# A change to a kernel

A Trainium2 kernel in raw Bass. Each change is traced through the code before it is run; then its result is given, and at the end why.

## The inputs

The reference program's inputs, by name, type and shape:

~~~text
x: float32 [8, 128, 256]
fside_S2_0: float32 [128]
ctx_2048: float32 [8, 128, 256]
L0_attn_Wq: float32 [256, 256]
L0_attn_Wk: float32 [256, 64]
L0_attn_Wv: float32 [256, 64]
L0_attn_Wo: float32 [256, 256]
L0_xattn_k: float32 [16, 256]
L0_ffn_w1: float32 [1024, 256]
L0_ffn_w2: float32 [1024, 256]
L0_ffn_w3: float32 [256, 1024]
~~~

## The kernel

This version passes the check below. Parts that the changes do not touch are left out, as marked.

~~~python
import concourse.bass as bass
import concourse.mybir as mybir
from contextlib import ExitStack
F32 = mybir.dt.float32
BF16 = mybir.dt.bfloat16
F16 = mybir.dt.float16
I8 = mybir.dt.int8
ALU = mybir.AluOpType
ACT = mybir.ActivationFunctionType
AX = mybir.AxisListType
P = 128
B = 8
C = 256
CK = C // P
NH, NKV, HD = 16, 4, 16
GRP = NH // NKV
QKW = (NH + NKV) * HD
QKVW = QKW + NKV * HD
PARTS = 6
NMR = 32
HP = P // 2
AUG = 7
STK = PARTS * HD + AUG
VC = 32
NV = 5
NRING = 4
NRAW = 4
HH = NH // 2
G, NI = 16, 8
U = 4
HB = B // 2
ROUNDS = 2 * G
NPAIR = ROUNDS // 2
SHARES = 4
NSLOT = 4
FF = 1024
FK = FF // P
QG = 64
QB = 127.0
LN_EPS = 1e-5
Q_EPS = 1e-5
X_LIFT, H_LIFT = 11, 8
T_COS, T_SIN, T_ID, T_MASK, T_AUG, T_SEL = 0, QKW, 2 * QKW, 2 * QKW + P, 2 * QKW + 2 * P, 2 * QKW + 2 * P + (NH + NKV) * AUG
T_END = T_SEL + HH
def at_step(stage, b, *which):
    if 0 <= b < B:
        stage(b, *which)
STATS_GROUPS = (slice(0, 1), slice(1, 2), slice(2, 4), slice(4, 6), slice(6, B))
def stats_group(b):
    return [n for n, seqs in enumerate(STATS_GROUPS) if seqs.start <= b < seqs.stop][0]
def decoder_layer(nc, x, x_t, ctx_g, skip, filt, wqkv, wo, w1t, w2t, w3t, table, out):
    with ExitStack() as stack:
        def sb(name, shape, dt=F32):
            return stack.enter_context(nc.sbuf_tensor(name, shape, dt))
        sems = {}
        def sem(name):
            if name not in sems:
                sems[name] = stack.enter_context(nc.semaphore(name))
            return sems[name]
# ... lines 60 to 112 left out
        sw = sb("sw", [P, 3])
        NX, NF = C // QG, FF // QG
# ... lines 115 to 134 left out
        hq = kv[:, :, :, :, :].rearrange("p (u v) m j i -> p u (v m j i)", u=2)
        ham = sb("ham", [P, 2, NF])
        hrc = sb("hrc", [P, 2, NF])
        hsc = sb("hsc", [P, 2, NF])
        hinv_up = sb("hinv_up", [P, 2])
        hinv = sb("hinv", [P, 2])
        htop = sb("htop", [P, 2])
        hrel = sb("hrel", [P, 2, NF])
        hout = sb("hout", [P, B])
# ... lines 144 to 146 left out
        hi8 = sb("hi8", [P, 2, FF], I8)
        hhi = sb("hhi", [P, 2, FK, P], F16)
        hlo = sb("hlo", [P, 2, FK, P], F16)
# ... lines 150 to 153 left out
        ring = stack.enter_context(nc.psum_tensor("ring", [P, NRING, 512], F32))
        duo = stack.enter_context(nc.psum_tensor("pq_pproj", [P, 2, 512], F32))
        pt = stack.enter_context(nc.psum_tensor("pt", [P, 512], F32))
        pacc = stack.enter_context(nc.psum_tensor("pacc", [P, 512], F32))
# ... lines 158 to 160 left out
        def qT(b):
            return turned[b % 3][:, 0:NH, :]
        def kT(b):
            return turned[b % 3][:, NH:, :]
        def turn_count(b):
            return 16 * ((b - 2) // 3 + 1)
        def split(t, n):
            return t.rearrange("p (g e) -> p g e", g=n)
        def repeat(t):
            return t[:, :].rearrange("p (o k) -> p o k", o=1).broadcast_to([P, GRP, P])
        def pair_bank(pair):
            return (pproj[:, :], duo[:, 0, :])[pair % 2]
        def hidden_banks(b):
            return (ring[:, 2, :], ring[:, 3, :]) if b == B - 1 else (duo[:, 0, :], pproj[:, :])
        def qkv_bank(b):
            return pacc if b in (1, 3, 5) else pproj
        def gate_banks(b):
            return duo if b == 0 else ring[:, 2:4, :]
        def down_bank(b):
            return pt if b == B - 2 else pacc
        def over(t, n):
            return t.rearrange("p (g o) -> p g o", o=1).broadcast_to([P, t.shape[1], n])
        @block.sync
        def _(sp):
            def load_turned(n, seqs):
                sp.dma_start(xT[:, :, seqs, :].rearrange("p k b t -> p k (b t)"),
                             x_t[:, seqs.start * P:seqs.stop * P].rearrange("(k p) n -> p k n", p=P)).then_inc(sem(f"xT_in{n}"), 16)
            sp.dma_start(wqkv_s[:, :, :], wqkv.rearrange("(k p) n -> p k n", p=P)).then_inc(sem("wqkv_in"), 16)
            sp.dma_start(xs[:, 0, :], x[0, :, :]).then_inc(sem("x_in0"), 16)
            load_turned(0, slice(0, 2))
            sp.dma_start(xs[:, 1, :], x[1, :, :]).then_inc(sem("x_in1"), 16)
            load_turned(1, slice(2, 4))
            sp.dma_start(xs[:, 2:4, :], x[2:4, :, :].rearrange("b p c -> p b c")).then_inc(sem("x_in2"), 16)
            load_turned(2, slice(4, B))
            sp.dma_start(xs[:, 4:B, :], x[4:B, :, :].rearrange("b p c -> p b c")).then_inc(sem("x_in3"), 16)
            sp.dma_start(wo_s[:, :, :], wo.rearrange("(k p) n -> p k n", p=P)).then_inc(sem("wo_in"), 16)
            sp.dma_start(skip_b[:, :], skip.rearrange("(o d) -> o d", o=1).broadcast_to([P, P])).then_inc(sem("skip_in"), 16)
            for half in range(2):
                sp.dma_start(cT[:, half, :, :, :].rearrange("p g m i -> p (g m i)"), ctx_g[:, half, :])\
                    .then_inc(sem(f"ctx_in{half}"), 16)
            for name, w, dst in (("w1_in", w1t, w1f), ("w2_in", w2t, w2f), ("w3_in", w3t, w3f)):
                sp.dma_start(dst[:, :, :], w.rearrange("(k p) n -> p k n", p=P)).then_inc(sem(name), 16)
            for u in range(U):
                sp.dma_start(toep[:, u, :], filt[u, :, :]).then_inc(sem(f"toep_in{u}"), 16)
            sp.wait_ge(sem("pads_ready"), 2)
            for b in range(2, B):
                sp.wait_ge(sem("k_hi_ready"), 2 * (b + 1))
                sp.wait_ge(sem("k_mid_ready"), b + 1)
                sp.wait_ge(sem("low_ready"), 2 * (b + 1))
                if b >= 3:
                    sp.wait_ge(sem("scoresT_ps"), 2 * (b - 2))
                sp.dma_start(turned[b % 3], qk[b % 2][:, :, :].rearrange("p h c -> p (h c)"), transpose=True)\
                    .then_inc(sem(f"qkT_in{b % 3}"), 16)
            for t in range(U, ROUNDS):
                sp.wait_ge(sem("conv_done"), t - U + 1)
                sp.dma_start(toep[:, t % U, :], filt[t % G, :, :]).then_inc(sem(f"toep_in{t % U}"), 16)
            for b in range(B):
                sp.wait_ge(sem("out_ready"), b + 1)
                sp.dma_start(out[b, :, :], res[:, b % 2, :]).then_inc(sem(f"out_stored{b % 2}"), 16)
            for u in range(2):
                sp.wait_ge(sem(f"out_stored{u}"), 16 * B // 2)
        @block.tensor
        def _(pe):
            mm, tr = nc.tensor.matmul, nc.tensor.transpose
            def weight_means():
                pe.wait_ge(sem("mean_c_ready"), 1)
                pe.wait_ge(sem("wqkv_in"), 16)
                for k in range(CK):
                    last = mm(ring[:, 0, 0:QKVW], mean_c[:, :], wqkv_s[:, k, :], start=(k == 0), stop=(k == CK - 1))
                last.then_inc(sem("wmean_ps"), 1)
            owner = []
            def pt_owner(name, value):
                owner[:] = [(name, value)]
            def pt_free(e):
                for name, value in owner:
                    e.wait_ge(sem(name), value)
            def qkv(b):
                if b in (0, 2, 4):
                    pe.wait_ge(sem(f"xT_in{b // 2}"), 16)
                if b == 0:
                    pe.wait_ge(sem("wqkv_ready"), 1)
                if b >= 2:
                    pe.wait_ge(sem("raw_ready"), b if b == B - 1 else b - 1)
                for k in range(CK):
                    last = mm(qkv_bank(b)[:, 0:QKVW], xT[:, k, b, :], wqkv_s[:, k, :], start=(k == 0), stop=(k == CK - 1))
                last.then_inc(sem("qkv_ps"), 1)
# ... lines 247 to 259 left out
            def t_k(b):
                u = b % 2
                pt_free(pe)
                for g in range(NKV):
                    last = tr(pt_bf[0:STK, g * P:(g + 1) * P], qk[u][:, NH + g, 0:STK], ident_bf[:, :])
                last.then_inc(sem("kT_ps"), 1)
                pt_owner("kT_ready", b + 1)
            def block_masks(r, weights, moving):
                for turn in range(2):
                    for n in range(2):
                        side = slice(n * HP, n * HP + HP)
                        bank = ring[side, 2 * r + (turn + n) % 2, :].rearrange("p (i k) -> p i k", i=GRP)
                        last = mm(bank[:, :, side], weights[side, side],
                                  moving[side, side].rearrange("p (o k) -> p o k", o=1).broadcast_to([HP, GRP, HP]),
                                  start=False, stop=True, tile_position=(n * HP, n * HP), skip_group_check=True)
                return last
# ... lines 276 to 294 left out
            def t_m(b, r):
                u = b % 2
                pe.wait_ge(sem("nm_ready"), 4 * b + 2 * (r + 1))
                pt_free(pe)
                tr(pt_bf[:, 0:P], nm_parts[:, u, r, :], ident_bf[:, :]).then_inc(sem("nmT_ps"), 1)
                pt_owner("nmT_ready", 2 * b + r + 1)
# ... lines 301 to 327 left out
            def t_p(b):
                pe.wait_ge(sem("pv_ready"), b + 1)
                if b == 0:
                    pe.wait_ge(sem("qT_ready1"), 2)
                else:
                    pe.wait_ge(sem("at_ready"), b)
                for i in range(GRP):
                    last = tr(duo[:, 0, i * P:(i + 1) * P], pv[:, b % 2, i, :], ident)
                last.then_inc(sem("pvT_ps"), 1)
            def t_a(b):
                u = b % 2
                pe.wait_ge(sem("at_ready"), b + 1)
                for k in range(CK):
                    last = tr(pacc[:, k * P:(k + 1) * P], at[:, u, k * P:(k + 1) * P], ident)
                last.then_inc(sem("atT_ps"), 1)
            def project(b):
                u = b % 2
                pe.wait_ge(sem("atT_ready"), b + 1)
                if b == 0:
                    pe.wait_ge(sem("wo_in"), 16)
                for k in range(CK):
                    last = mm(pacc[:, 0:C], atT[:, u, k, :], wo_s[:, k, :], start=(k == 0), stop=(k == CK - 1))
                last.then_inc(sem("proj_ps"), 1)
            def t_v(b):
                u = b % 2
                pe.wait_ge(sem("vn_ready"), b + 1)
                pt_free(pe)
                for k in range(CK):
                    last = tr(pt[:, k * P:(k + 1) * P], vn[:, u, k * P:(k + 1) * P], ident)
                last.then_inc(sem("vT_ps"), 1)
                pt_owner("vT_ready", b + 1)
# ... lines 359 to 371 left out
            def keep_warm(bank, n):
                for _ in range(n):
                    mm(bank, blank[:, 0:P], blank[:, :], start=True, stop=True)
# ... lines 375 to 443 left out
            def scale_means():
                pe.wait_ge(sem("asum_ready"), 3)
                pe.wait_ge(sem("ones_ready"), 1)
                pe.wait_ge(sem("x2_ready"), B)
                mm(pacc[:, 0:3], mean_ones[:, :], asum[:, :], start=True, stop=True).then_inc(sem("sw_ps"), 1)
            def t_xq(b):
                pe.wait_ge(sem("xq_ready"), b // 2 + 1)
                if b == 0:
                    pe.wait_ge(sem("vT_ready"), B)
                pt_free(pe)
                for k in range(CK):
                    last = mm(pt[:, k * P:(k + 1) * P], xq[:, b, k * P:(k + 1) * P], ident, is_transpose=True,
                              start=(k == 0), stop=(k == CK - 1))
                last.then_inc(sem("xqT_ps"), 1)
            def less_xhi(b):
                u = b % 2
                pe.wait_ge(sem("xhi_ready"), b + 1)
                mm(pt[:, 0:C], neg_ident_bf[:, :], xhi[:, u, :, :].rearrange("p k t -> p (k t)"), start=False, stop=True,
                   skip_group_check=True)\
                    .then_inc(sem("xlo_ps"), 1)
                pt_owner("xlo_ready", b + 1)
            def up(b, m):
                u = b % 2
                pe.wait_ge(sem("xlo_ready"), b + 1)
                if b == 0:
                    pe.wait_ge(sem("signs_ready"), 3)
                    if m == 0:
                        pe.wait_ge(sem("x3_ready"), 2)
                    else:
                        pe.wait_ge(sem("z_ready"), NPAIR - 1)
                elif b == 1 and m == 0:
                    pe.wait_ge(sem("z_ready"), NPAIR + 1)
                else:
                    pe.wait_ge(sem(("gate_ready", "hid_ready")[m]), b)
                w = (w1s, w2s)[m]
                for f in range(2):
                    n = 0
                    for part in (xhi, xlo):
                        for k in range(CK):
                            last = mm((gate_banks(b), ring)[m][:, f, :], part[:, u, k, :], w[:, k, f * 512:(f + 1) * 512],
                                      start=(n == 0), stop=(n == 2 * CK - 1))
                            n += 1
                last.then_inc(sem(("gate_ps", "up_ps")[m]), 1)
            def t_h(b):
                u = b % 2
                pe.wait_ge(sem("hq_ready"), b + 1)
                if b == B - 1:
                    pe.wait_ge(sem("gate_ready"), B)
                elif b >= 1:
                    pe.wait_ge(sem("hlo_ready"), 2 * b)
                else:
                    pe.wait_ge(sem("x3_ready"), B // 2)
                for k in range(FK):
                    bank = hidden_banks(b)[k // 4]
                    last = mm(bank[:, (k % 4) * P:(k % 4 + 1) * P], hq[:, u, k * P:(k + 1) * P], ident,
                              is_transpose=True, start=(k % 4 == 0), stop=(k % 4 == 3))
                    if k % 4 == 3:
                        last.then_inc(sem("hT_ps"), 1)
            def less_hhi(b):
                u = b % 2
                for j in range(2):
                    pe.wait_ge(sem("hhi_ready"), 2 * b + j + 1)
                    mm(hidden_banks(b)[j], neg_ident_bf[:, :], hhi[:, u, 4 * j:4 * j + 4, :].rearrange("p k t -> p (k t)"),
                       start=False, stop=True, skip_group_check=True).then_inc(sem("hlo_ps"), 1)
            def down(b):
                u = b % 2
                if b == B - 2:
                    pe.wait_ge(sem("xlo_ready"), B)
                elif b >= 1:
                    pe.wait_ge(sem("out_ready"), min(b, B - 2))
                for k in range(FK):
                    mm(down_bank(b)[:, 0:C], hhi[:, u, k, :], w3s[:, k, :], start=(k == 0), stop=False)
            def down_low(b):
                u = b % 2
                for k in range(FK):
                    if k % 4 == 0:
                        pe.wait_ge(sem("hlo_ready"), 2 * b + k // 4 + 1)
                    last = mm(down_bank(b)[:, 0:C], hlo[:, u, k, :], w3s[:, k, :], start=False, stop=(k == FK - 1))
                last.then_inc(sem("down_ps"), 1)
            pe.wait_ge(sem("neg_ready"), 1)
            for t in range(10, ROUNDS):
                conv(t)
                if t == G + 7:
                    scale_means()
                if t in (G + 4, G + 5):
                    t_o(2 * (t - G - 4))
                    t_o(2 * (t - G - 4) + 1)
            t_xq(0)
            less_xhi(0)
            pe.wait_ge(sem("sw_ready"), 2)
            for s in range(B + 2):
                at_step(up, s, 0)
                at_step(t_h, s - 2)
                at_step(up, s, 1)
                if s == 0:
# ... lines 539 to 546 left out
        def _(act):
            copy = nc.scalar.copy
            act.dma_start(tab[:, :], table).then_inc(sem("table_in"), 16)
            def e_qkv(b):
                u = b % 2
                act.wait_ge(sem("qkv_ps"), b + 1)
                if b >= NRAW:
                    act.wait_ge(sem("rot_ready"), b - NRAW + 1)
                    act.wait_ge(sem("vaug_ready"), b - NRAW + 1)
                act.wait_ge(sem("rs1_ready"), stats_group(b) + 1)
                nc.scalar.activation(raw[:, b % NRAW, :], qkv_bank(b)[:, 0:QKVW], ACT.Copy, scale=rs1[:, b:b + 1])\
                    .then_inc(sem("raw_ready"), 1)
            def hi_parts(b):
# ... lines 560 to 564 left out
                if b >= 4:
                    act.wait_ge(sem(f"qkT_in{(b - 2) % 3}"), turn_count(b - 2))
                q = split(rot[:, u, 0:NH * HD], NH)
                k = split(rot[:, u, NH * HD:QKW], NKV)
                dst = qk[u][:, 0:NH, 0:3 * HD].rearrange("p h (s d) -> p h s d", s=3)
                copy(dst, q.rearrange("p h (o d) -> p h o d", o=1).broadcast_to([P, NH, 3, HD])).then_inc(sem("hi_ready"), 1)
# ... lines 571 to 574 left out
            def mids(b):
                u = b % 2
                act.wait_ge(sem("rest_ready"), b + 1)
                q = split(rest[:, u, 0:NH * HD], NH)
                k = split(rest[:, u, NH * HD:QKW], NKV)
                dst = qk[u][:, 0:NH, 3 * HD:5 * HD].rearrange("p h (s d) -> p h s d", s=2)
                copy(dst, q.rearrange("p h (o d) -> p h o d", o=1).broadcast_to([P, NH, 2, HD]))\
                    .then_inc(sem("mid_ready"), 1)
                kd = qk[u][:, NH:NH + NKV, :]
                copy(kd[:, :, HD:2 * HD], k).then_inc(sem("mid_ready"), 1)
                copy(kd[:, :, 4 * HD:5 * HD], k).then_inc(sem("k_mid_ready"), 1)
            def e_k(b):
                u = b % 2
                act.wait_ge(sem("kT_ps"), b + 1)
                if b >= 2:
                    act.wait_ge(sem("scoresT_ps"), 2 * (b - 1))
                copy(kT(b)[0:STK, :, :].rearrange("p g t -> p (g t)"), pt_bf[0:STK, 0:NKV * P]).then_inc(sem("kT_ready"), 1)
            def e_m(b, r):
                u = b % 2
                act.wait_ge(sem("nmT_ps"), 2 * b + r + 1)
                if b >= 2:
                    act.wait_ge(sem("scoresT_ps"), 2 * (b - 2) + r + 1)
                copy(nmT[:, u, r, :], pt_bf[:, 0:P]).then_inc(sem("nmT_ready"), 1)
            def exps(b, r):
                u = b % 2
                act.wait_ge(sem("scoresT_ps"), 2 * b + r + 1)
                if b >= 2:
                    act.wait_ge(sem("values_ps"), b - 1)
                src = ring[:, 2 * r:2 * r + 2, :].rearrange("p g t -> p (g t)")
                nc.scalar.activation(pT[:, u, 8 * r:8 * r + 8, :].rearrange("p h t -> p (h t)"), src, ACT.Exp)\
                    .then_inc(sem("exp_done"), 1)
            def e_pv(b):
                act.wait_ge(sem("values_ps"), b + 1)
                if b >= 2:
                    act.wait_ge(sem("pvT_ps"), b - 1)
                copy(pv[:, b % 2, :, :].rearrange("p i t -> p (i t)"), pacc[:, :]).then_inc(sem("pv_ready"), 1)
            def e_a(b):
                u = b % 2
                act.wait_ge(sem("atT_ps"), b + 1)
                if b >= 2:
                    act.wait_ge(sem("proj_ps"), b - 1)
                copy(atT[:, u, :, :].rearrange("p k t -> p (k t)"), pacc[:, 0:C]).then_inc(sem("atT_ready"), 1)
            def e_v(b):
                act.wait_ge(sem("vT_ps"), b + 1)
                copy(vT[:, b // HB, :, b % HB::HB, :].rearrange("p g k i -> p k g i"),
                     pt[:, 0:C].rearrange("p (k g i) -> p k g i", k=CK, g=G)).then_inc(sem("vT_ready"), 1)
# ... lines 621 to 624 left out
            copy(mask_bf[:, :], tab[:, T_MASK:T_MASK + P]).then_inc(sem("consts_ready"), 1)
            copy(sel_bf[:, :, :], over(tab[:, T_SEL:T_SEL + HH], P)).then_inc(sem("consts_ready"), 1)
            e_qkv(0)
            e_qkv(1)
# ... lines 629 to 668 left out
            def e_xq(b):
                u = b % 2
                act.wait_ge(sem("xqT_ps"), b + 1)
                if b >= 2:
                    act.wait_ge(sem("up_ps"), b - 1)
                copy(xhi[:, u, :, :].rearrange("p k t -> p (k t)"), pt[:, 0:C]).then_inc(sem("xhi_ready"), 1)
            def silu(b):
                u = b % 2
                act.wait_ge(sem("gate_ps"), b + 1)
                if b == 0:
                    act.wait_ge(sem("sw_ready"), 2)
                if b >= 2:
                    act.wait_ge(sem("hid_ready"), b - 1)
                nc.scalar.activation(gate[:, u, :], gate_banks(b)[:, 0:2, :].rearrange("p g t -> p (g t)"), ACT.Silu,
                                     scale=sw[:, 0:1]).then_inc(sem("gate_ready"), 1)
            def round_h(b):
                u = b % 2
                act.wait_ge(sem("hscaled"), b + 1)
                if b >= 2:
                    act.wait_ge(sem("hq_ready"), b - 1)
                copy(hi8[:, u, :], hv[:, u, :]).then_inc(sem("hround_ready"), 1)
            def e_h(b, j):
                u = b % 2
                act.wait_ge(sem("hT_ps"), 2 * b + j + 1)
                if b >= 2:
                    act.wait_ge(sem("down_ps"), b - 1)
                src = hidden_banks(b)[j]
                copy(hhi[:, u, 4 * j:4 * j + 4, :].rearrange("p k t -> p (k t)"), src).then_inc(sem("hhi_ready"), 1)
            def low_x(b):
                u = b % 2
                act.wait_ge(sem("xlo_ps"), b + 1)
                copy(xlo[:, u, :, :].rearrange("p k t -> p (k t)"), pt[:, 0:C]).then_inc(sem("xlo_ready"), 1)
            def low_h(b, j):
                u = b % 2
                act.wait_ge(sem("hlo_ps"), 2 * b + j + 1)
                src = hidden_banks(b)[j]
                copy(hlo[:, u, 4 * j:4 * j + 4, :].rearrange("p k t -> p (k t)"), src).then_inc(sem("hlo_ready"), 1)
            def norm3(b):
                act.wait_ge(sem("nb3_ready"), b // HB + 1)
                nc.scalar.activation(x3n[:, b, :], xs[:, b, :], ACT.Identity, bias=nb3[:, b:b + 1], scale=rs3[:, b:b + 1])\
                    .then_inc(sem("x3n_ready"), 1)
            for b in range(HB):
                norm3(b)
            e_xq(0)
            low_x(0)
            for s in range(B + 2):
                at_step(silu, s)
                at_step(e_h, s - 2, 0)
                at_step(e_h, s - 2, 1)
                if s > 1 and s < B:
                    at_step(round_h, s - 1)
                at_step(e_xq, s + 1)
                at_step(low_h, s - 2, 0)
                at_step(low_h, s - 2, 1)
                at_step(low_x, s + 1)
                if s == 1:
                    round_h(0)
                if s in (2, 3):
                    norm3(2 * s)
                    norm3(2 * s + 1)
        @block.vector
        def _(v):
            V = nc.vector
            tt, ts = V.tensor_tensor, V.tensor_scalar
            def wait(name, value):
                v.wait_ge(sem(name), value)
            def stats1(b):
                wait(f"x_in{min(b, 2)}", 16)
                V.bn_stats(st1[:, b, :], xs[:, b, :]).then_inc(sem("st1_ready"), 1)
                wait("st1_ready", b + 1)
                V.bn_aggr(mv1[:, b, :], st1[:, b, :]).then_inc(sem("mv1_ready"), 1)
                wait("mv1_ready", b + 1)
                ts(ve1[:, b:b + 1], mv1[:, b, 1:2], LN_EPS, None, ALU.add).then_inc(sem("ve1_ready"), 1)
            def stats1_of(*seqs):
                wait("x_in2" if seqs[0] < 4 else "x_in3", 16)
                for b in seqs:
                    V.bn_stats(st1[:, b, :], xs[:, b, :]).then_inc(sem("st1_ready"), 1)
            def moments1(n):
                seqs = STATS_GROUPS[n]
                for b in range(seqs.start, seqs.stop):
                    wait("st1_ready", b + 1)
                    V.bn_aggr(mv1[:, b, :], st1[:, b, :]).then_inc(sem("mv1_ready"), 1)
                wait("mv1_ready", seqs.stop)
                ts(ve1[:, seqs], mv1[:, seqs, 1], LN_EPS, None, ALU.add).then_inc(sem("ve1_ready"), 1)
            def centre_weights():
                wait("wmean_ps", 1)
                tt(wqkv_s[:, :, :], wqkv_s[:, :, :],
                   ring[:, 0, 0:QKVW].rearrange("p (o n) -> p o n", o=1).broadcast_to([P, CK, QKVW]), ALU.subtract)\
                    .then_inc(sem("wqkv_ready"), 1)
            def first_cosines(b):
                wait("raw_ready", b + 1)
                if b:
                    wait("rot_ready", b)
                tt(rot_a[:, :], raw[:, b, 0:QKW], tab[:, T_COS:T_COS + QKW], ALU.mult).then_inc(sem("first_cos"), 1)
            def rope(b):
                u = b % 2
                if b < 2:
                    wait("first_cos", b + 1)
                else:
                    wait("cos_terms", b - 1)
                wait("sin_terms", 2 * (b + 1))
                if b >= 2:
                    wait("hi_ready", 2 * (b - 1))
                    wait("k_hi_ready", 2 * (b - 1))
                tt(rot[:, u, :], rot_a[:, :], rot_b[:, :], ALU.add).then_inc(sem("rot_ready"), 1)
            def rests(b):
                u = b % 2
                wait("hi_ready", 2 * (b + 1))
                tt(split(rest[:, u, :], NH + NKV), split(rot[:, u, :], NH + NKV), qk[u][:, :, 0:HD], ALU.subtract)\
                    .then_inc(sem("rest_ready"), 1)
            def lows(b):
                u = b % 2
                wait("mid_ready", 2 * (b + 1))
                r = split(rest[:, u, :], NH + NKV)
                tt(qk[u][:, 0:NH, 5 * HD:6 * HD], r[:, 0:NH, :], qk[u][:, 0:NH, 3 * HD:4 * HD], ALU.subtract)\
                    .then_inc(sem("low_ready"), 1)
                tt(qk[u][:, NH:NH + NKV, 2 * HD:3 * HD], r[:, NH:NH + NKV, :], qk[u][:, NH:NH + NKV, HD:2 * HD],
                   ALU.subtract).then_inc(sem("low_ready"), 1)
            def e_q(b, r):
                u = b % 2
                wait("qT_ps", 2 * b + r + 1)
                if b >= 2:
                    wait("scoresT_ps", 2 * (b - 1))
                V.tensor_copy(qT(b)[0:STK, 8 * r:8 * r + 8, :].rearrange("p h t -> p (h t)"), pq[0:STK, :])\
                    .then_inc(sem(f"qT_ready{r}"), 1)
            def maxima(b, r):
# ... lines 795 to 799 left out
                V.tensor_reduce(nmax[:, u, heads],
                                ring[:, 2 * r:2 * r + 2, :].rearrange("p g (i k) -> p (g i) k", i=GRP),
                                AX.X, ALU.max, negate=True).then_inc(sem("max_done"), 1)
                wait("max_done", 2 * b + r + 1)
                if b >= 2:
# ... lines 805 to 808 left out
                found = split(nmax[:, u, heads], 2)
                V.tensor_copy(groups[:, :, 0:GRP], found).then_inc(sem("nm_ready"), 1)
                wait("nm_ready", 4 * b + 2 * r + 1)
                tt(groups[:, :, GRP:2 * GRP], found, groups[:, :, 0:GRP], ALU.subtract).then_inc(sem("nm_ready"), 1)
            def normalise(b):
                u = b % 2
# ... lines 815 to 824 left out
            def residual2(b):
                u = b % 2
                wait("proj_ps", b + 1)
                tt(xs[:, b, :], pacc[:, 0:C], xs[:, b, :], ALU.add).then_inc(sem("x2_ready"), 1)
            def moments2(b):
                u = b % 2
                wait("x2_ready", b + 1)
                V.bn_stats(st2[:, u, :], xs[:, b, :]).then_inc(sem("st2_ready"), 1)
                wait("st2_ready", b + 1)
                V.bn_aggr(mv2[:, u, :], st2[:, u, :]).then_inc(sem("mv2_ready"), 1)
                wait("mv2_ready", b + 1)
                ts(ve2[:, u:u + 1], mv2[:, u, 1:2], LN_EPS, None, ALU.add).then_inc(sem("ve2_ready"), 1)
            def norm2(b):
                u = b % 2
                wait("rs2_ready", b + 1)
                if b >= 2:
                    wait("vT_ps", b - 1)
                ts(vn[:, u, :], xs[:, b, :], mv2[:, u, 0:1], rs2[:, u:u + 1], ALU.subtract, ALU.mult)\
                    .then_inc(sem("vn_ready"), 1)
            def skip_sums(half):
                wait("skv_ready", (half + 1) * HB)
                V.tensor_reduce(wsk[:, half, :, :], skc[:, half, :, :].rearrange("p m (g i) -> p m g i", i=NI),
                                AX.X, ALU.add).then_inc(sem("wsk_ready"), 1)
            def gate_and_sum(t, rounds=2):
                half, g = t // G, slice(t % G, t % G + rounds)
                n = rounds * CK * HB
                slot = t % NSLOT
                done = t // 2 + 1 + (t == ROUNDS - 1)
                wait("conv_done", t + rounds)
                zt = z[:, slot * CK * HB:slot * CK * HB + n, :, :]
                y = ring[:, slot:slot + rounds, :].rearrange("p r (m j i) -> p (r m) j i", j=NI, i=NI)
                ci = cT[:, half, g, :, :].rearrange("p g m (o i) -> p (g m) o i", o=1).broadcast_to([P, n, NI, NI])
                tt(zt, y, ci, ALU.mult).then_inc(sem("z_ready"), 1)
                wait("z_ready", done)
                chans = slice(g.start * NI, g.stop * NI)
                V.tensor_reduce(oT[:, half, :, chans].rearrange("p m (r j) -> p r m j", r=rounds),
                                zt.rearrange("p (r m) j i -> p r m j i", r=rounds), AX.X, ALU.add)\
                    .then_inc(sem("oT_ready"), 1)
# ... lines 863 to 892 left out
            for s in range(1, B):
# ... lines 894 to 901 left out
                at_step(rope, s + 3)
            ts(neg_ident_bf[:, :], ident, -1.0, None, ALU.mult).then_inc(sem("neg_ready"), 1)
            moments2(B - 3)
            normalise(B - 2)
# ... lines 906 to 919 left out
            def scale_factors():
                wait("sw_ps", 1)
                ts(sw[:, 0:2], pacc[:, 0:2], 2.0 ** -X_LIFT, None, ALU.mult).then_inc(sem("sw_ready"), 1)
                ts(sw[:, 2:3], pacc[:, 2:3], 2.0 ** -H_LIFT, None, ALU.mult).then_inc(sem("sw_ready"), 1)
            def residual3(pair):
                wait("conv_ps", 2 * (pair + 1))
                both = xs[:, 2 * pair:2 * pair + 2, :].rearrange("p b c -> p (b c)")
                tt(both, pair_bank(pair), both, ALU.add).then_inc(sem("x3_ready"), 1)
                wait("x3_ready", pair + 1)
                for b in (2 * pair, 2 * pair + 1):
                    V.bn_stats(st3[:, b, :], xs[:, b, :]).then_inc(sem("st3_ready"), 1)
            def moments3(half):
                for b in range(half * HB, half * HB + HB):
                    wait("st3_ready", b + 1)
                    V.bn_aggr(mv3[:, b, :], st3[:, b, :]).then_inc(sem("mv3_ready"), 1)
            def scales_x(pair):
                seqs = slice(2 * pair, 2 * pair + 2)
                def groups(t):
                    return t[:, seqs, :].rearrange("p b c -> p (b c)")
                wait("x3n_ready", seqs.stop)
                V.tensor_reduce(groups(xam), split(groups(x3n), 2 * NX), AX.X, ALU.max, apply_absolute_value=True)\
                    .then_inc(sem("x_amax"), 1)
                wait("x_amax", pair + 1)
                ts(groups(xsc), groups(xam), Q_EPS, 1.0 / QB, ALU.max, ALU.mult).then_inc(sem("x_sc"), 1)
                wait("x_sc", pair + 1)
                V.reciprocal(groups(xrc), groups(xsc)).then_inc(sem("x_rc"), 1)
                ts(groups(xsc_up), groups(xsc), 2.0 ** X_LIFT, None, ALU.mult).then_inc(sem("xsc_up_ready"), 1)
                wait("x_rc", pair + 1)
                tt(split(groups(xv), 2 * NX), split(groups(x3n), 2 * NX), over(groups(xrc), QG), ALU.mult)\
                    .then_inc(sem("xscaled"), 1)
            def dequant_x(pair):
                seqs = slice(2 * pair, 2 * pair + 2)
                def groups(t):
                    return t[:, seqs, :].rearrange("p b c -> p (b c)")
                wait("xscaled", pair + 1)
                wait("xsc_up_ready", pair + 1)
                V.scalar_tensor_tensor(split(groups(xq), 2 * NX), split(groups(xv), 2 * NX), -QB, over(groups(xsc_up), QG),
                                       ALU.max, ALU.mult).then_inc(sem("xq_ready"), 1)
            def scales(am, rc, sc, src, groups, name, b, eps):
                u = b % 2
                V.tensor_reduce(am[:, u, :], split(src[:, u, :], groups), AX.X, ALU.max, apply_absolute_value=True)\
                    .then_inc(sem(name + "_amax"), 1)
                wait(name + "_amax", b + 1)
                ts(sc[:, u, :], am[:, u, :], eps, 1.0 / QB, ALU.max, ALU.mult).then_inc(sem(name + "_sc"), 1)
                wait(name + "_sc", b + 1)
                V.reciprocal(rc[:, u, :], sc[:, u, :]).then_inc(sem(name + "_rc"), 1)
            def hidden(b):
                u = b % 2
                wait("up_ps", b + 1)
                wait("gate_ready", b + 1)
                if b >= 2:
                    wait("hscaled", b - 1)
                V.scalar_tensor_tensor(hid[:, u, :], ring[:, 0:2, :].rearrange("p g t -> p (g t)"), sw[:, 1:2],
                                       gate[:, u, :], ALU.mult, ALU.mult).then_inc(sem("hid_ready"), 1)
            def scales_h(b):
                u = b % 2
                wait("hid_ready", b + 1)
                scales(ham, hrc, hsc, hid, NF, "h", b, Q_EPS)
                V.tensor_reduce(htop[:, u:u + 1], hsc[:, u, :], AX.X, ALU.max).then_inc(sem("htop_ready"), 1)
                wait("h_rc", b + 1)
                V.tensor_reduce(hinv[:, u:u + 1], hrc[:, u, :], AX.X, ALU.min).then_inc(sem("hinv_ready"), 1)
            def scale_last():
                u = (B - 1) % 2
                wait("h_rc", B)
                tt(split(hi8[:, u, :], NF), split(hid[:, u, :], NF), over(hrc[:, u, :], QG), ALU.mult)\
                    .then_inc(sem("last_round"), 1)
            def dequant_h(b):
                u = b % 2
                if b == B - 1:
                    wait("last_round", 1)
                else:
                    wait("hround_ready", b + 1)
                wait("hrel_ready", b + 1)
                if b >= 2:
                    wait("hT_ps", 2 * (b - 1))
                V.scalar_tensor_tensor(split(hq[:, u, :], NF), split(hi8[:, u, :], NF), -QB, over(hrel[:, u, :], QG),
                                       ALU.max, ALU.mult).then_inc(sem("hq_ready"), 1)
            def result(b):
                u = b % 2
                wait("down_ps", b + 1)
                wait("hout_ready", b + 1)
                if b >= 2:
                    wait(f"out_stored{u}", 16 * (b // 2))
                V.scalar_tensor_tensor(res[:, u, :], down_bank(b)[:, 0:C], hout[:, b:b + 1], xs[:, b, :], ALU.mult, ALU.add)\
                    .then_inc(sem("out_ready"), 1)
            skip_sums(1)
            for t in range(14, ROUNDS - 2, 2):
                gate_and_sum(t)
                if t in (G + 2, G + 4):
                    residual3((t - G - 2) // 2)
                if t == G + 4:
                    moments3(0)
                if t == G + 6:
                    scale_factors()
                if t == G + 8:
                    scales_x(0)
                if t == G + 10:
                    dequant_x(0)
            gate_and_sum(ROUNDS - 2, 1)
            gate_and_sum(ROUNDS - 1, 1)
            for s in range(B + 3):
                if s != B:
                    at_step(result, s - 3)
                if s == HB:
                    scales_x(3)
                    dequant_x(3)
                at_step(hidden, s)
                if s == 1:
                    residual3(3)
                at_step(dequant_h, s - 1)
                if s == B:
                    result(s - 3)
                at_step(scales_h, s)
                if s == 0:
                    scales_x(1)
                    dequant_x(1)
                    residual3(2)
                if s == 1:
                    moments3(1)
                if s == 2:
                    scales_x(2)
                    dequant_x(2)
                if s == B - 1:
                    scale_last()
        @block.gpsimd
        def _(gp):
            Q = nc.gpsimd
            Q.memset(mean_c[:, :], 1.0 / C).then_inc(sem("mean_c_ready"), 1)
            Q.memset(half_neg[:, :], -0.5).then_inc(sem("half_ready"), 1)
            Q.memset(nm_parts[:, :, :, :], 1.0).then_inc(sem("nm_filled"), 1)
            Q.memset(ln_eps[:, :], LN_EPS).then_inc(sem("eps_ready"), 1)
            Q.memset(zero[:, :], 0.0).then_inc(sem("eps_ready"), 1)
            Q.memset(h_lift[:, :], 2.0 ** H_LIFT).then_inc(sem("eps_ready"), 1)
            Q.memset(mean_ones[:, :], 1.0 / (C * FF)).then_inc(sem("ones_ready"), 1)
            Q.memset(vaug[:, :, :, :], 0.0).then_inc(sem("vaug_ones"), 1)
            gp.wait_ge(sem("vaug_ones"), 1)
            Q.memset(vaug[:, :, :, HD:HD + 1], 1.0).then_inc(sem("vaug_ones"), 1)
            gp.wait_ge(sem("half_ready"), 1)
            def rsqrt1(n):
                gp.wait_ge(sem("ve1_ready"), n + 1)
                which = STATS_GROUPS[n]
                Q.tensor_tensor(rs1[:, which], ve1[:, which], half_neg[:, which], ALU.pow).then_inc(sem("rs1_ready"), 1)
            def v_copy(b):
                gp.wait_ge(sem("raw_ready"), b + 1)
                if b == 0:
                    gp.wait_ge(sem("vaug_ones"), 2)
                if b >= NV:
                    gp.wait_ge(sem("values_ps"), b - NV + 1)
                Q.tensor_copy(vaug[:, b % NV, :, 0:HD], split(raw[:, b % NRAW, QKW:QKVW], NKV)).then_inc(sem("vaug_ready"), 1)
            def terms(b):
                u = b % 2
# ... lines 1071 to 1075 left out
                if b >= 2:
                    Q.tensor_tensor(rot_a[:, :], raw[:, b % NRAW, 0:QKW], tab[:, T_COS:T_COS + QKW], ALU.mult)\
                        .then_inc(sem("cos_terms"), 1)
                rv = raw[:, b % NRAW, 0:QKW].rearrange("p (h s d) -> p h s d", s=2, d=HD // 2)
                tv = tab[:, T_SIN:T_SIN + QKW].rearrange("p (h s d) -> p h s d", s=2, d=HD // 2)
                ov = rot_b[:, :].rearrange("p (h s d) -> p h s d", s=2, d=HD // 2)
                for s in range(2):
                    Q.tensor_tensor(ov[:, :, s, :], rv[:, :, 1 - s, :], tv[:, :, s, :], ALU.mult)\
                        .then_inc(sem("sin_terms"), 1)
            def skip_sum(b):
                half, rows = b // HB, slice(b % HB, CK * HB, HB)
                def of(t):
                    return t[:, half, :, rows, :].rearrange("p g k i -> p k g i")
# ... lines 1089 to 1093 left out
                Q.tensor_tensor(mine, of(cT),
                                skip_b[:, :].rearrange("p (o g i) -> p o g i", o=1, g=G).broadcast_to([P, CK, G, NI]),
                                ALU.mult).then_inc(sem("skc_ready"), 1)
                gp.wait_ge(sem("vT_ready"), b + 1)
                gp.wait_ge(sem("skc_ready"), b + 1)
                Q.tensor_tensor(mine, mine, of(vT), ALU.mult).then_inc(sem("skv_ready"), 1)
            def rsqrt2(b):
                u = b % 2
                gp.wait_ge(sem("ve2_ready"), b + 1)
                if b >= 2:
                    gp.wait_ge(sem("vn_ready"), b - 1)
                Q.tensor_tensor(rs2[:, u:u + 1], ve2[:, u:u + 1], half_neg[:, 0:1], ALU.pow).then_inc(sem("rs2_ready"), 1)
            def products(t):
                shape = [P, CK * HB, NI, NI]
                gp.wait_ge(sem("vT_ready"), (t // G + 1) * HB)
                if t == 0:
                    gp.wait_ge(sem("qkv_ps"), B)
                if t >= NSLOT:
                    gp.wait_ge(sem("conv_done"), t - NSLOT + 1)
                vi = vT[:, t // G, t % G, :, :].rearrange("p m (o i) -> p m o i", o=1).broadcast_to(shape)
                cj = cT[:, t // G, t % G, :, :].rearrange("p m (j o) -> p m j o", o=1).broadcast_to(shape)
                Q.tensor_tensor(kv[:, t % NSLOT, :, :, :], vi, cj, ALU.mult).then_inc(sem("kv_ready"), 1)
            def skip_share(n):
                half, gs = n // SHARES, slice(n % SHARES * (G // SHARES), (n % SHARES + 1) * (G // SHARES))
                gp.wait_ge(sem("wsk_ready"), half + 1)
                chans = slice(gs.start * NI, gs.stop * NI)
                Q.tensor_tensor(skc[:, half, :, chans].rearrange("p m (g i) -> p m g i", i=NI),
                                cT[:, half, gs, :, :].rearrange("p g m i -> p m g i"),
                                wsk[:, half, :, gs].rearrange("p m (g o) -> p m g o", o=1)
                                .broadcast_to([P, CK * HB, G // SHARES, NI]), ALU.mult).then_inc(sem("skip_ready"), 1)
            for u in range(2):
                Q.memset(qk[u][:, :, STK:], 0.0).then_inc(sem("pads_ready"), 1)
# ... lines 1126 to 1167 left out
            def moments3(half):
                seqs = slice(half * HB, half * HB + HB)
                gp.wait_ge(sem("mv3_ready"), seqs.stop)
                Q.tensor_tensor(ve3[:, seqs], mv3[:, seqs, 1], ln_eps[:, :].broadcast_to([P, HB]), ALU.add)\
                    .then_inc(sem("ve3_ready"), 1)
                Q.tensor_tensor(nmean[:, seqs], zero[:, :].broadcast_to([P, HB]), mv3[:, seqs, 0], ALU.subtract)\
                    .then_inc(sem("nmean_ready"), 1)
                gp.wait_ge(sem("ve3_ready"), half + 1)
                Q.tensor_tensor(rs3[:, seqs], ve3[:, seqs], half_neg[:, seqs], ALU.pow).then_inc(sem("rs3_ready"), 1)
                gp.wait_ge(sem("rs3_ready"), half + 1)
                gp.wait_ge(sem("nmean_ready"), half + 1)
                Q.tensor_tensor(nb3[:, seqs], nmean[:, seqs], rs3[:, seqs], ALU.mult).then_inc(sem("nb3_ready"), 1)
            gp.wait_ge(sem("eps_ready"), 3)
            for t in range(14, ROUNDS):
                products(t)
                if t % 2 and t < 26:
                    skip_share((t - 15) // 2 + 2)
                if t == G + 10:
                    moments3(0)
            def scale_h(b):
                u = b % 2
                gp.wait_ge(sem("h_rc"), b + 1)
                if b >= 2:
                    gp.wait_ge(sem("hround_ready"), b - 1)
                Q.tensor_tensor(split(hv[:, u, :], NF), split(hid[:, u, :], NF), over(hrc[:, u, :], QG), ALU.mult)\
                    .then_inc(sem("hscaled"), 1)
            def relative_h(b):
                u = b % 2
                gp.wait_ge(sem("hinv_ready"), b + 1)
                gp.wait_ge(sem("htop_ready"), b + 1)
                if b >= 2:
                    gp.wait_ge(sem("hq_ready"), b - 1)
                Q.tensor_tensor(hinv_up[:, u:u + 1], hinv[:, u:u + 1], h_lift[:, :], ALU.mult).then_inc(sem("hinv_up_ready"), 1)
                gp.wait_ge(sem("hinv_up_ready"), b + 1)
                Q.tensor_tensor(hrel[:, u, :], hsc[:, u, :], hinv_up[:, u:u + 1].broadcast_to([P, NF]), ALU.mult)\
                    .then_inc(sem("hrel_ready"), 1)
                Q.tensor_tensor(hout[:, b:b + 1], htop[:, u:u + 1], sw[:, 2:3], ALU.mult).then_inc(sem("hout_ready"), 1)
            for s in range(B):
                if s < B - 1:
                    at_step(scale_h, s)
                at_step(relative_h, s)
                if s == 1:
                    moments3(1)
def _tables(np):
    half = HD // 2
    theta = (np.float32(1.0) / np.power(np.float32(10000.0), np.arange(half, dtype=np.float32) / np.float32(half))).astype(np.float32)
    freq = np.outer(np.arange(P, dtype=np.float32), theta).astype(np.float32)
    cos, sin = np.cos(freq).astype(np.float32), np.sin(freq).astype(np.float32)
    t = np.zeros((P, T_END), np.float32)
    for h in range(NH + NKV):
        f = np.float32(HD ** -0.5 if h < NH else 1.0)
        c = T_COS + h * HD
        t[:, c:c + half], t[:, c + half:c + HD] = cos * f, cos * f
        c = T_SIN + h * HD
        t[:, c:c + half], t[:, c + half:c + HD] = -sin * f, sin * f
    t[:, T_ID:T_ID + P] = np.eye(P, dtype=np.float32)
    pos = np.arange(P)
    t[:, T_MASK:T_MASK + P] = np.where(pos[None, :] > pos[:, None], np.float32(-2.0 ** 100), np.float32(0.0))
    def parts(a):
        out, rest = [], a.astype(np.float32)
        for _ in range(3):
            bits = rest.view(np.uint32)
            hi = ((bits + np.uint32(0x7FFF) + ((bits >> np.uint32(16)) & np.uint32(1))) & np.uint32(0xFFFF0000)).view(np.float32)
            out.append(hi)
            rest = (rest - hi).astype(np.float32)
        return out
    slopes = np.power(np.float32(2.0), -8.0 * np.arange(1, NH + 1, dtype=np.float32) / NH).astype(np.float32)
    centred = (pos - P // 2).astype(np.float32)
    aug = t[:, T_AUG:T_AUG + (NH + NKV) * AUG].reshape(P, NH + NKV, AUG)
    aug = np.zeros((P, NH + NKV, AUG), np.float32)
    for h in range(NH):
        aug[:, h, 0:3] = np.array([p[0] for p in parts(slopes[h:h + 1])], np.float32)
        aug[:, h, 3:6] = np.stack(parts(-slopes[h] * centred), axis=1)
    aug[:, NH:, 0:3] = centred[:, None, None]
    aug[:, NH:, 3:6] = 1.0
    aug[:P // 2, :NH, 6] = np.float32(-2.0 ** 100)
    aug[P // 2:, NH:, 6] = 1.0
    t[:, T_AUG:T_AUG + (NH + NKV) * AUG] = aug.reshape(P, -1)
    for r in range(2 * HH):
        t[r // HH * NMR + r % HH, T_SEL + r // HH * GRP + r % GRP] = 1.0
    return t
def kernel(x, fside_S2_0, ctx_2048, L0_attn_Wq, L0_attn_Wk, L0_attn_Wv, L0_attn_Wo, L0_xattn_k,
# ... lines 1250 to 1269 left out
    aps = {n: nc.dram_tensor(n, a.shape, F32, kind="ExternalInput").ap() for n, a in arrays.items()}
    out = nc.dram_tensor("out", (B, P, C), F32, kind="ExternalOutput").ap()
# ... lines 1272 to 1275 left out
~~~

## The check

Each version is built for the chip and then run in the instruction-level simulator with its race detector on. The run must end, and the outputs must be finite and agree with the reference within bounds. A version can fail by a data race, a semaphore race, a deadlock, NaN or inf, wrong values, a read of memory that it has not written, or a refusal by the build. The simulator fills memory that was never written with NaN and refuses most reads of bytes that still belong to an earlier tile. The race detector takes semaphore waits and drains, with what follows from them, as order. Queue order serves between TensorE's matmuls and transposes, except in the row-tile case below; on another engine it does not order a compute instruction's write after an earlier compute instruction's read, whatever the distance. It also counts as data races, when nothing orders them, two engines on one PSUM bank and 32-partition quadrant, reads included; two matmuls from different row tiles of one tiling mode into one bank and quadrant; and two Pool instructions in which different Q7 cores both read or both write the same 16 partitions, the cores being counted from each operand's start partition. A wait on an engine's compute instruction covers its earlier compute instructions. Most reads of SBUF or PSUM bytes last written under another tensor's name are refused, padding included.

## Change 1, to the kernel above

~~~diff
--- before.py
+++ after.py
@@ -494,6 +494,8 @@
                 else:
                     pe.wait_ge(sem("x3_ready"), B // 2)
                 for k in range(FK):
+                    if b == B - 1 and k == FK // 2:
+                        pe.wait_ge(sem("hq_ready"), B + 1)
                     bank = hidden_banks(b)[k // 4]
                     last = mm(bank[:, (k % 4) * P:(k % 4 + 1) * P], hq[:, u, k * P:(k + 1) * P], ident,
                               is_transpose=True, start=(k % 4 == 0), stop=(k % 4 == 3))
@@ -502,7 +504,10 @@
             def less_hhi(b):
                 u = b % 2
                 for j in range(2):
-                    pe.wait_ge(sem("hhi_ready"), 2 * b + j + 1)
+                    if b == B - 1 and j == 1:
+                        pe.wait_ge(sem("last_hi"), 1)
+                    else:
+                        pe.wait_ge(sem("hhi_ready"), 2 * b + j + 1)
                     mm(hidden_banks(b)[j], neg_ident_bf[:, :], hhi[:, u, 4 * j:4 * j + 4, :].rearrange("p k t -> p (k t)"),
                        start=False, stop=True, skip_group_check=True).then_inc(sem("hlo_ps"), 1)
             def down(b):
@@ -517,7 +522,10 @@
                 u = b % 2
                 for k in range(FK):
                     if k % 4 == 0:
-                        pe.wait_ge(sem("hlo_ready"), 2 * b + k // 4 + 1)
+                        if b == B - 1 and k:
+                            pe.wait_ge(sem("last_low"), 1)
+                        else:
+                            pe.wait_ge(sem("hlo_ready"), 2 * b + k // 4 + 1)
                     last = mm(down_bank(b)[:, 0:C], hlo[:, u, k, :], w3s[:, k, :], start=False, stop=(k == FK - 1))
                 last.then_inc(sem("down_ps"), 1)
             pe.wait_ge(sem("neg_ready"), 1)
@@ -714,12 +722,14 @@
             for s in range(B + 2):
                 at_step(silu, s)
                 at_step(e_h, s - 2, 0)
-                at_step(e_h, s - 2, 1)
-                if s > 1 and s < B:
+                if s != B + 1:
+                    at_step(e_h, s - 2, 1)
+                if s > 1 and s < B - 1:
                     at_step(round_h, s - 1)
                 at_step(e_xq, s + 1)
                 at_step(low_h, s - 2, 0)
-                at_step(low_h, s - 2, 1)
+                if s != B + 1:
+                    at_step(low_h, s - 2, 1)
                 at_step(low_x, s + 1)
                 if s == 1:
                     round_h(0)
@@ -975,25 +985,41 @@
                 u = b % 2
                 wait("hid_ready", b + 1)
                 scales(ham, hrc, hsc, hid, NF, "h", b, Q_EPS)
+                if b == B - 1:
+                    wait("hout_ready", b - 1)
                 V.tensor_reduce(htop[:, u:u + 1], hsc[:, u, :], AX.X, ALU.max).then_inc(sem("htop_ready"), 1)
                 wait("h_rc", b + 1)
                 V.tensor_reduce(hinv[:, u:u + 1], hrc[:, u, :], AX.X, ALU.min).then_inc(sem("hinv_ready"), 1)
-            def scale_last():
-                u = (B - 1) % 2
-                wait("h_rc", B)
+            def scale_last(b):
+                u = b % 2
+                wait("hinv_ready", b + 1)
+                ts(hrel[:, u, :], hsc[:, u, :], hinv[:, u:u + 1], 2.0 ** H_LIFT, ALU.mult, ALU.mult).then_inc(sem("last_rel"), 1)
+                wait("h_rc", b + 1)
                 tt(split(hi8[:, u, :], NF), split(hid[:, u, :], NF), over(hrc[:, u, :], QG), ALU.mult)\
                     .then_inc(sem("last_round"), 1)
             def dequant_h(b):
                 u = b % 2
-                if b == B - 1:
-                    wait("last_round", 1)
+                if b >= B - 2:
+                    wait("last_round", b - B + 3)
+                    wait("last_rel", b - B + 3)
                 else:
                     wait("hround_ready", b + 1)
-                wait("hrel_ready", b + 1)
+                    wait("hrel_ready", b + 1)
                 if b >= 2:
                     wait("hT_ps", 2 * (b - 1))
-                V.scalar_tensor_tensor(split(hq[:, u, :], NF), split(hi8[:, u, :], NF), -QB, over(hrel[:, u, :], QG),
-                                       ALU.max, ALU.mult).then_inc(sem("hq_ready"), 1)
+                pieces = 2 if b == B - 1 else 1
+                for n in range(pieces):
+                    cols = slice(n * FF // pieces, (n + 1) * FF // pieces)
+                    groups = slice(n * NF // pieces, (n + 1) * NF // pieces)
+                    V.scalar_tensor_tensor(split(hq[:, u, cols], NF // pieces), split(hi8[:, u, cols], NF // pieces), -QB,
+                                           over(hrel[:, u, groups], QG), ALU.max, ALU.mult).then_inc(sem("hq_ready"), 1)
+            def last_high():
+                wait("hT_ps", 2 * B)
+                wait("down_ps", B - 2)
+                V.tensor_copy(hhi[:, 1, 4:8, :].rearrange("p k t -> p (k t)"), hidden_banks(B - 1)[1]).then_inc(sem("last_hi"), 1)
+            def last_low():
+                wait("hlo_ps", 2 * B)
+                V.tensor_copy(hlo[:, 1, 4:8, :].rearrange("p k t -> p (k t)"), hidden_banks(B - 1)[1]).then_inc(sem("last_low"), 1)
             def result(b):
                 u = b % 2
                 wait("down_ps", b + 1)
@@ -1017,8 +1043,8 @@
                     dequant_x(0)
             gate_and_sum(ROUNDS - 2, 1)
             gate_and_sum(ROUNDS - 1, 1)
-            for s in range(B + 3):
-                if s != B:
+            for s in range(B):
+                if s < B - 1:
                     at_step(result, s - 3)
                 if s == HB:
                     scales_x(3)
@@ -1026,9 +1052,8 @@
                 at_step(hidden, s)
                 if s == 1:
                     residual3(3)
-                at_step(dequant_h, s - 1)
-                if s == B:
-                    result(s - 3)
+                if s < B - 1:
+                    at_step(dequant_h, s - 1)
                 at_step(scales_h, s)
                 if s == 0:
                     scales_x(1)
@@ -1039,8 +1064,17 @@
                 if s == 2:
                     scales_x(2)
                     dequant_x(2)
-                if s == B - 1:
-                    scale_last()
+                if s >= B - 2:
+                    scale_last(s)
+                if s == B - 2:
+                    result(s - 2)
+                    dequant_h(s)
+            dequant_h(B - 1)
+            result(B - 3)
+            last_high()
+            result(B - 2)
+            last_low()
+            result(B - 1)
         @block.gpsimd
         def _(gp):
             Q = nc.gpsimd
@@ -1202,10 +1236,16 @@
                 Q.tensor_tensor(hrel[:, u, :], hsc[:, u, :], hinv_up[:, u:u + 1].broadcast_to([P, NF]), ALU.mult)\
                     .then_inc(sem("hrel_ready"), 1)
                 Q.tensor_tensor(hout[:, b:b + 1], htop[:, u:u + 1], sw[:, 2:3], ALU.mult).then_inc(sem("hout_ready"), 1)
+            def out_scale(b):
+                u = b % 2
+                gp.wait_ge(sem("htop_ready"), b + 1)
+                Q.tensor_tensor(hout[:, b:b + 1], htop[:, u:u + 1], sw[:, 2:3], ALU.mult).then_inc(sem("hout_ready"), 1)
             for s in range(B):
-                if s < B - 1:
-                    at_step(scale_h, s)
-                at_step(relative_h, s)
+                if s < B - 2:
+                    scale_h(s)
+                    relative_h(s)
+                else:
+                    out_scale(s)
                 if s == 1:
                     moments3(1)
 def _tables(np):
~~~

### Trace

1. The diff, hunk by hunk.
   - `t_h`: for b=7, an extra wait `hq_ready` >= 9 at k=4.
   - `less_hhi`: for b=7, j=1 waits on the new semaphore `last_hi`. It touches ring bank 3.
   - `down_low`: for b=7, k=4 waits on the new `last_low`.
   - ACT loop: `e_h(7,1)`, `low_h(7,1)`, `round_h(6)` are removed.
   - `scales_h`: for b=7, waits `hout_ready` >= 6 before `htop`.
   - `scale_last(b)`: now runs for 6 and 7. It writes `hrel` (new `last_rel`) and `hi8` (`last_round`).
   - `dequant_h`: new waits for 6 and 7, and two pieces for b=7. `last_high` and `last_low` copy ring bank 3 into `hhi`/`hlo[:, 1, 4:8]`.
   - Vector loop: B steps, with an explicit tail.
   - Pool: `out_scale` replaces `scale_h`/`relative_h` for 6 and 7.

2. Counts of `hq_ready`. `dequant_h` runs for 0..5 at s=1..6, then for 6 at the end of s=6, giving 7. b=7 adds two, giving 8 and 9. `t_h(0)` waits 1, `t_h(4)` waits 5, `t_h(7)` waits 8 and then 9. The first four transposes read `hq[:, 1, 0:512]`, while piece 1 writes columns 512 to 1023, so the bytes are disjoint. Shapes: FF/2=512 and NF/2=8 groups of 64. `over(hrel[:, u, groups], QG)` is [P, 8, 64], which matches.

3. Counts of the moved work. ACT runs `round_h(0)` at s=1, then s=2..6 gives 1..5, so `hround_ready` ends at 6. Pool's `scale_h` 0..5 gives `hscaled` 6. `dequant_h(5)` needs 6 and `hidden(7)` needs `hscaled` 6, both reached. `hrel_ready` ends at 6, and the largest remaining wait is `dequant_h(5)`'s 6. `hout_ready` is 6 from `relative_h` plus 2 from `out_scale`, so `result(7)`'s 8 is reached. `last_rel` and `last_round` are 1 and 2, and `b - B + 3` is 1 and 2.

4. Can `scale_last(6)` overwrite `hrel[:, 0, :]` while `dequant_h(4)` still reads it? Both are Vector instructions, and queue order does not serve for a write after a read. Between them, `scales` waits `h_amax` >= 7, an increment made by an instruction later than `dequant_h(4)`, and that covers it. Pool's write in `relative_h(4)` is behind `hrel_ready`. For b=7, `hrel[:, 1]` was read by `dequant_h(5)` at s=6, and the `h_amax` >= 8 wait covers that. The same waits cover the reads of `hi8`. The earlier ACT writes `round_h(4)` and `round_h(5)` are covered by the `hround_ready` waits in `dequant_h`.

5. Does removing the later `hrel_ready` waits expose Pool's reads? `scales_h(6)` writes slot 0 of `hsc`, `htop` and `hinv`, which `relative_h(4)` reads. `dequant_h(5)` just before it waits `hrel_ready` >= 6, an instruction in `relative_h(5)`, covering all of `relative_h(4)`, its `hout` product included. `scales_h(7)` writes slot 1. `hsc` and `hinv` were read by `relative_h(5)` up to its `hrel` product, which is covered by that same 6. The `htop` read by `hout(5)` comes after that product and is not covered by it. The added `wait("hout_ready", b - 1)`, value 6, closes exactly this. `hrc[:, 1]` and `hid[:, 1]` were read by `scale_h(5)`, and `hidden(7)` waits `hscaled` 6.

6. Operands of the new `ts`: `hsc` and `hinv[:, u:u+1]` are both SBUF and start at partition 0. A pointer scalar together with an immediate is what the Trainium skill's vector page allows. That page also warns that a DRAIN does not make a same-engine statistic safe as a scalar; `wait("hinv_ready", b + 1)` stands in front. `hsc` is covered by the `h_sc` and `h_rc` waits. The value is `hsc * hinv * 256`, which equals the old `hsc * (hinv * 256)` because 256 is a power of two.

7. Can Vector's copy out of ring bank 3 meet another engine? `hidden_banks(7)` is ring banks 2 and 3. PE finishes k=4..7 before `hT_ps` is 16, and `last_high` waits for that. PE may meanwhile run `less_hhi(7)` j=0 on bank 2 after `hhi_ready` 15, and ACT's `e_h(7,0)` reads bank 2 after `hT_ps` 15. The j=1 matmul waits `last_hi`. `last_low` waits `hlo_ps` 16 and `low_h(7,0)` reads bank 2. The Trainium skill's PSUM page counts collisions per bank and quadrant, and no pair shares a bank unordered. `silu(7)`'s earlier read is behind `gate_ready` 8.

8. Who else touches `hhi[:, 1, 4:8]`? `e_h(5,1)` wrote it, and `less_hhi(5)`, `down(5)` and `down_low(5)` read it or precede `down_ps` 6. `last_high` waits `down_ps` 6. `less_hhi(5)` had waited `hhi_ready` 12, so the ACT write is ordered too. For `hlo[:, 1, 4:8]`, `down_low(5)` waited `hlo_ready` 12 and `result(5)` waited `down_ps` 6. After the removal `hhi_ready` ends at 15 and `hlo_ready` at 15. The waits are 15 for j=0 and 15 for k=0, with the other halves on `last_hi` and `last_low`. `down(7)` has no hhi wait of its own; its call is in the lines left out, where it has to follow `less_hhi(7)` as before.

9. Can the new order on Vector block? At s=6, `result(4)` needs `down_ps` 5. PE's path to it is `t_h(4)` (`hq_ready` 5, already given at s=5), ACT's `e_h(4)` and `low_h(4)`, and `down(4)` with `out_ready` 4 from `result(3)` at the start of s=6. Nothing there needs `dequant_h(6)`. Even a `down_low(4)` placed in PE step 7 would need only `hq_ready` 6 and `hid_ready` 7, both given.

10. Tail: `dequant_h(7)` needs `hT_ps` 12, from `t_h(5)`. `result(5)` needs `down_ps` 6, with `down(5)` waiting `out_ready` 5 from `result(4)`. `last_high` needs `t_h(7)`, fed by `hq_ready` 9. `result(6)` needs `down_ps` 7, from the pt bank, independent of later Vector work. `down(7)` needs `out_ready` 6, given by `result(5)`. `last_low` follows `less_hhi(7)` j=1, then `result(7)`. `res` slots: `result(5)` waits `out_stored1` 32 and `result(6)` waits `out_stored0` 48, both behind earlier results. No cycle appears.

11. Pool `out_scale(6)` waits `htop_ready` 7, which also covers Vector's earlier write of `sw`. It writes a separate `hout` column, and all operands start at partition 0, so the cores stay aligned. New storage is none, only three semaphores.

12. Weighing: no count falls short and every reused slot has a covering wait. The riskiest access is the write of `htop[:, 1]` in `scales_h(7)` against Pool's `hout(5)` read, closed by `wait("hout_ready", b - 1)`. Next is Vector's write of `hhi[:, 1, 4:8]`, closed by `wait("down_ps", B - 2)`. The remaining uncertainty is the PE call order in the missing lines. The forecast is a pass.

Verdict before the run: it passes the check (chance of passing: 91 in 100).

### Result

The version passed the check. It also gave the right result on a Trainium2 chip.

## Why change 1 passed

A near version failed with a data race:

~~~text
RaceCondition: Single-core race (core 0)
WRITE(htop) without proper synchronization with prior op READ(htop) which is Pool instruction #147, but this WRITE is only synchronized with Pool instructions through #146.
Prior Instruction I-3167 :  PL TensorTensor out=[dt.float32@hout_set+5:[[8, 128], [1, 1]]] in=[dt.float32@htop_set+1:[[2, 128], [1, 1]], dt.float32@sw_set+2:[[3, 128], [1, 1]]] op=AluOpType.mult  update:S[hout_ready]++1
Current Instruction I-2817 : DVE TensorReduce out=[dt.float32@htop_set+1:[[2, 128], [1, 1]]] in=[dt.float32@hsc_set+16:[[32, 128], [1, 16]]] op=AluOpType.max axis=AxisListType.X  update:S[htop_ready]++1
~~~

From that version to this one:

~~~diff
--- before.py
+++ after.py
@@ -986,4 +986,6 @@
                 wait("hid_ready", b + 1)
                 scales(ham, hrc, hsc, hid, NF, "h", b, Q_EPS)
+                if b == B - 1:
+                    wait("hout_ready", b - 1)
                 V.tensor_reduce(htop[:, u:u + 1], hsc[:, u, :], AX.X, ALU.max).then_inc(sem("htop_ready"), 1)
                 wait("h_rc", b + 1)
~~~

The tightest place is slot 1 of `htop`. `scales_h(7)` overwrites it, and Pool's last product in `relative_h(5)`, `hout[:, b:b + 1]` from `htop[:, u:u + 1]`, reads it.

In the kernel before the change `dequant_h(6)` ran before `scales_h(7)` and waited `hrel_ready` >= 7. That increment came from `relative_h(6)`, after the `hout` product of sequence 5, so it covered the read.

The change replaces `relative_h(6)` by `out_scale`, and `dequant_h(6)` now waits `last_rel` instead. The largest `hrel_ready` wait left is 6, made by the `hrel` product just before that read. The added `wait("hout_ready", b - 1)`, value 6, is met only by the `hout` product of sequence 5 and closes the gap.

The near version differs only in lacking this wait. Its message names the pair: Pool #147 reads `htop_set+1` and writes `hout_set+5`, while the Vector write is ordered "only ... through #146". That fits #146 being the `hrel` product.

The rule comes from the check's text and the message: a wait on an engine's compute instruction covers its earlier compute instructions, not its later ones. The architecture page likewise says engines run in parallel and are ordered only through semaphores.

The trace in hindsight. The forecast was right. Step 5 decided it: it found that `hrel_ready` 6 stops one Pool instruction short of the `htop` read, and that `hout_ready` 6 closes it. The near version's message confirms that pair.

`hq_ready` ends at 9, `hround_ready` at 6, `hhi_ready` and `hlo_ready` at 15, and `hout_ready` at 8.

Steps 8 and 12 left the order of the PE calls open, since it stands partly in left-out lines. The pass settles that `down(7)` is ordered after the writes of `hhi`, and that the new Vector order in steps 9 and 10 does not block. The separate chip run gave the right result.

To carry over. When a change removes or replaces a wait, list every read on the other engine that its value covered, including those issued after the instruction that makes the next lower increment, and find for each the wait that now stands before the slot is rewritten.
